# A change to a kernel

A Trainium2 kernel in raw Bass. Each change is traced through the code before it is run; then its result is given, and at the end why.

## The inputs

From the reference program:

~~~python
kernel_name = 'mk_gnn_resnorm_d2_gnn_r32_cf1a9b'
~~~

The reference program's inputs, by name, type and shape:

~~~text
x: float32 [3125, 128]
src: int32 [100000]
dst: int32 [100000]
L0_gnn_W_l0: float32 [128, 128]
L0_gnn_b_l0: float32 [128]
L0_gnn_W_r0: float32 [128, 128]
L0_gnn_W_l1: float32 [128, 128]
L0_gnn_b_l1: float32 [128]
L0_gnn_W_r1: float32 [128, 128]
L1_gnn_W_in: float32 [128, 256]
L1_gnn_b_in: float32 [256]
L1_gnn_router_W: float32 [3, 512, 8]
L1_gnn_router_b: float32 [3, 8]
L1_gnn_weak_W: float32 [3, 4, 256, 256]
L1_gnn_weak_b: float32 [3, 4, 256]
L1_gnn_strong_W1: float32 [3, 4, 256, 512]
L1_gnn_strong_b1: float32 [3, 4, 512]
L1_gnn_strong_W2: float32 [3, 4, 512, 256]
L1_gnn_strong_b2: float32 [3, 4, 256]
L1_gnn_conf_W: float32 [3, 256, 1]
L1_gnn_conf_b: float32 [3, 1]
L1_gnn_W_out: float32 [256, 128]
L1_gnn_b_out: float32 [128]
~~~

## The kernel

This version passes the check below. Parts that the changes do not touch are left out, as marked.

~~~python
from contextlib import ExitStack
import concourse.bass as bass
from concourse import mybir
from concourse.alu_op_type import AluOpType as ALU
ACT = mybir.ActivationFunctionType
F32 = mybir.dt.float32
F32R = mybir.dt.float32r
BF16 = mybir.dt.bfloat16
I32 = mybir.dt.int32
U32 = mybir.dt.uint32
EPE = mybir.EngineType.PE
EDVE = mybir.EngineType.DVE
EPOOL = mybir.EngineType.Pool
EACT = mybir.EngineType.Activation
P = 128
N = 3125
E = 100000
S = 25
CE = 125
C = E // CE
CP = 100
CJ = C // CP
W = 4
NW = S * P // W
WC = W * S
T = C + NW
G = 8
B16 = 16
RS = 8
GA = 4 * WC
PAD = 512 - GA
NOH = 4
NST = 2
EC = (NST + 1) * WC
FAR = 384
TP = 400
ABSENT_DST = 8000
# ... lines 38 to 44 left out
H = 256
# ... lines 46 to 60 left out
XW = 264
# ... lines 62 to 70 left out
def build(nc, x, src, dst, Wl0, bl0, Wr0, Wl1, bl1, Wr1, W_in, b_in, router_W, router_b, weak_W, weak_b,
          strong_W1, strong_b1, strong_W2, strong_b2, conf_W, conf_b, W_out, b_out, out):
    with ExitStack() as ctx:
# ... lines 74 to 79 left out
        psum = ctx.enter_context(nc.psum_tensor("psum", [P, 8, 512], F32))
# ... lines 81 to 90 left out
        used = [0, P]
        def carve(shape, dt, rows=P):
            n = 1
            for k in shape:
                n *= k
            cols = n * (1 if dt == BF16 else 2)
            a = arena[0:rows, used[0]:used[0] + cols]
            used[0] += cols
            assert used[0] <= 103900, used[0]
            a = a if dt == BF16 else a.bitcast(dt)
            names = "abcd"[:len(shape)]
            if len(shape) > 1:
                a = a.rearrange(f"p ({' '.join(names)}) -> p {' '.join(names)}", **dict(zip(names[1:], shape[1:])))
            return a
        adj = carve([NW * WC], BF16)
        build_from = used[0]
        zeros_b = carve([P], BF16)
        iota2 = carve([P, 2], BF16)
        lo_of = carve([T], BF16, CE)
        lead_of = carve([T // G * NST], BF16, CE)
        loc_of = carve([T // G * (G - NST)], BF16, CE)
        iota_e = carve([EC, 2], BF16)
        w_off = carve([T // G], I32, 1)
        w_rel = carve([T // G * (G - NST)], I32, 1)
        oh1 = carve([NOH, B16 // 2, P, 2], BF16, CE)
        wf = oh1[0:1].rearrange("p b n c z -> p (b n c z)")[:, 0:2 * T].bitcast(F32)
        first_w = carve([8, WC], BF16)
        tables_from = used[0]
        step_no = carve([T], F32)
        wdiff = carve([TP], F32, CE)
        iota_f = carve([P], F32)
        ones_b = carve([512], BF16)
        first = carve([4, CE], BF16, 1)
        last_w = carve([CJ], I32, CP)
# ... lines 125 to 130 stand in the diff
        used[0] = tables_from
        oh2 = carve([NOH, B16 // G * (G - NST) // 2, WC, 2], BF16, CE)
        ohe = carve([2, B16 // G, EC, 2], BF16, CE)
        assert tables_to <= used[0]
        EK = 2 * CJ * CE * 2
        used[0] = NW * WC - (5 * EK + 2 * CJ * TP)
        tail_from = used[0]
        edge_src = carve([2, CJ, CE], I32, CP)
# ... lines 139 to 144 stand in the diff
        used[0] = build_from
        ring = carve([NK, SK, BN], BF16)
        x_all_from = used[0]
        x_all = carve([S, D], F32)
        used[0] = x_all_from
        aggx = carve([BN], F32)
        xT = carve([BN], F32)
        st = carve([TB, 3, H], BF16)
        assert used[0] <= x_all_from + 2 * S * D
        used[0] = 0
        hs = carve([S, 3, H], BF16)
        recip = carve([S * P], F32)
        assert used[0] == S * 2 * H * 2
        halves = nc.alloc_sbuf_tensor_at("halves", [P, S, 2, H], F32R, offset=arena_at)
        weights_from = used[0]
        w1 = carve([3 * NS, 2, M], F32)
        w2 = carve([NS, FT, H], F32)
        weights_to = used[0]
        used[0] = weights_from
        w1f = carve([23 * 2 * M], F32)
        one_w = w1f[:, 20 * 2 * M:22 * 2 * M].rearrange("p (f n) -> p f n", f=FT)
        no_w = w1f[:, 22 * 2 * M:23 * 2 * M]
# ... lines 167 to 173 left out
        wl = [carve([D], F32) for _ in range(2)]
        wr = [carve([D], F32) for _ in range(2)]
        w_in = carve([H], F32)
        w_out = carve([2, D], F32)
        bl = [carve([D], F32) for _ in range(2)]
# ... lines 179 to 190 left out
        tabs = carve([6, SLOTS], I32, 1)
# ... lines 192 to 203 left out
        assert used[0] <= build_from, used[0]
        used[0] = weights_from
        h_new = nc.alloc_sbuf_tensor_at("h_new", [P, S, H], F32, offset=arena_at + 2 * used[0])
        used[0] += 2 * S * H
        assert used[0] <= weights_to
        used[0] = build_from
        ring3 = nc.alloc_sbuf_tensor_at("ring3", [P, 3, SK, BN], BF16, offset=arena_at + 2 * used[0])
        used[0] += 3 * SK * BN
        wide_b = nc.alloc_sbuf_tensor_at("wide_b", [P, SK, BN], F32R, offset=arena_at + 2 * used[0])
        assert used[0] + 2 * SK * BN == x_all_from
        wide_a = nc.alloc_sbuf_tensor_at("wide_a", [P, SK, BN], F32R, offset=arena_at + 2 * x_all_from)
        adj32 = (wide_a, wide_b)
        used[0] = build_from
# ... lines 217 to 221 left out
        assert used[0] <= x_all_from, used[0]
# ... lines 223 to 226 left out
        part_no = sb("part_no", [P, 1], F32)
# ... lines 228 to 242 left out
        zrow = sb("zrow", [P, XW], F32)
# ... lines 244 to 252 left out
        s_in = sem("edges_in"); s_const = sem("constants"); s_v = sem("vector_steps"); s_past = sem("chunks_past")
        s_gath = sem("keys_gathered"); s_tab = sem("offsets_ready"); s_lo = sem("sources_ready"); s_pad = sem("edges_padded")
        s_gread = sem("keys_read")
        s_oh1 = sem("source_one_hots"); s_oh2 = sem("window_one_hots"); s_ohe = sem("leading_one_hots"); s_step = sem("superstep_summed")
        s_stage = sem("first_window_staged"); s_wide = sem("new_windows_copied"); s_first = sem("first_window_added"); s_zero = sem("adjacency_zeroed")
# ... lines 258 to 272 left out
        s_zx = sem("sorted_rows_zeroed"); s_zrow = sem("zero_row_ready")
# ... lines 274 to 297 left out
        LJ = (CJ - 1) * CP * CE
# ... lines 299 to 320 left out
        def layout(eng, copy, ks):
            view = adj.rearrange("p (w s d) -> p s w d", s=S, d=W)
            NWB = BN // W
            def block_pieces(b, head=False):
                for k in ks:
                    if not head:
                        eng.wait_ge(s_dump[k], b * 16)
                    for s in range(SK):
                        ins = copy(ring[:, k, s].rearrange("p (w d) -> p w d", d=W),
                                   view[:, k * SK + s, bass.ds(b * NWB, NWB)])
                    ins.then_inc(s_rel[k], 1)
# ... lines 332 to 335 left out
        def _(sp):
            sp.wait_ge(s_pad, 2)
            for a, b in ((edge_src, src), (edge_dst, dst)):
                sp.dma_start(a[:, 0], b.rearrange("(j p e) -> p j e", p=CP, e=CE)).then_inc(s_in, 16)
                sp.dma_start(a[:, 1, 0:CJ - 1], b[CE:CE + LJ].rearrange("(j p e) -> p j e", p=CP, e=CE)).then_inc(s_in, 16)
                sp.dma_start(a[0:CP - 1, 1, CJ - 1], b[CE + LJ:E].rearrange("(p e) -> p e", e=CE)).then_inc(s_in, 16)
            for l in range(NL):
# ... lines 343 to 346 left out
                sp.dma_start(rbias[:, l, 0:NE], router_b[l:l + 1].broadcast_to((P, NE))).then_inc(s_wt, 16)
                sp.dma_start(rbias[:, l, NE:NE + 1], conf_b[l:l + 1].broadcast_to((P, 1))).then_inc(s_wt, 16)
# ... lines 349 to 352 left out
            sp.wait_ge(s_zrow, 1)
            for e in range(NE):
                n = CAP // P
                sp.dma_start(xs_d[e * CAP:(e + 1) * CAP].rearrange("(p r) c -> p (r c)", p=P).rearrange("p (n z) -> p n z", n=n),
                              zrow[:, :].unsqueeze(1).broadcast_to((P, n, XW))).then_inc(s_zx, 16)
            sp.dma_start(h_rows[P * S:P * S + SLOTS * M].rearrange("(p r) f -> p r f", p=P),
                         zrow[:, 0:H].unsqueeze(1).broadcast_to((P, SLOTS * M // P, H))).then_inc(s_zx, 16)
# ... lines 360 to 373 left out
            for o, i in ((bl[0], bl0), (bl[1], bl1), (b_outb, b_out), (b_inb, b_in)):
                sp.dma_start(o, i.unsqueeze(0).broadcast_to((P, i.shape[0]))).then_inc(s_wt, 16)
            def expert_weights(l):
# ... lines 377 to 381 left out
                sp.dma_start(b2[:, 0:NS], strong_b2[l:l + 1].broadcast_to((P, NS, H))).then_inc(s_wexp, 16)
# ... lines 383 to 476 left out
                for b in range(NB):
                    if p == 2 and b:
                        first_pieces(b)
                        expert_states(p, b)
                    elif p > 2:
                        for k in range(NK):
                            if b or k > 2:
                                expert_piece(p, b, k)
                        if b == 1:
                            sp.wait_ge(c_lo, len(UNITS) * (p - 2))
                            expert_weights(p - 2)
                        expert_states(p, b)
                slots_in(p)
                for u in range(len(UNITS)):
                    new_states_in(p, u)
                    if 3 <= u < 6 and p < 4:
                        expert_piece(p + 1, 0, u - 3)
            for b in range(NB):
                final_residual_in(b)
            sp.wait_ge(f_st[0], 16 * 3 + 16)
            sp.wait_ge(f_st[1], 16 * 2)
        @block.gpsimd
# ... lines 499 to 518 stand in the diff
                    w_off[0:1, bass.ds(i * RS, RS)], engines=(EPOOL,), min_val=0, max_val=(NW - G - 1) * WC,
                    skip_runtime_bounds_check_because="a window's offset")
                for u in range(RS):
                    pool.wait_ge(s_stage, i * RS + u + 1)
                    pool.wait_ge(s_wide, i * RS + u + 1)
                    pool.wait_ge(s_first, i * RS + u + 1)
                    a = adj[:, bass.ds(off[u], WC)]
                    pool.tensor_tensor(a, first_w[:, u % 8], a, ALU.add).then_inc(s_first, 1)
            with pool.Fori(0, T // G // RS) as i:
                adds(i)
            pool.memset(ones_s[:, :], 1.0).then_inc(s_prep, 1)
            pool.iota(eno[:, :], [[1, NE]], base=0, channel_multiplier=0, allow_small_or_imprecise_dtypes=True).then_inc(s_prep, 1)
            for l in range(NL):
                pool.memset(rw[:, l, 2:4, NE:NE + 1], 0.0).then_inc(s_prep, 1)
            pool.iota(cap0[:, :], [[CAP, NE]], base=0, channel_multiplier=0, allow_small_or_imprecise_dtypes=True).then_inc(s_prep, 1)
            pool.iota(nxt[:, :], [[CAP, NE]], base=0, channel_multiplier=0, allow_small_or_imprecise_dtypes=True).then_inc(s_prep, 1)
            pool.iota(slot_no[:, :], [[1, SLOTS]], base=0, channel_multiplier=0, allow_small_or_imprecise_dtypes=True).then_inc(s_prep, 1)
            pool.iota(fulls[:, :], [[M, 13]], base=0, channel_multiplier=0, allow_small_or_imprecise_dtypes=True).then_inc(s_prep, 1)
            pool.iota(row_no[:, :], [[P, 2]], base=0, channel_multiplier=1, allow_small_or_imprecise_dtypes=True).then_inc(s_prep, 1)
            pool.iota(spare[:, :, :], [[M, SLOTS], [P, 2]], base=P * S, channel_multiplier=1, allow_small_or_imprecise_dtypes=True).then_inc(s_prep, 1)
            pool.iota(goal[:, :], [[1, S]], base=0, channel_multiplier=S, allow_small_or_imprecise_dtypes=True).then_inc(s_prep, 1)
            pool.memset(sel[:, :, :], 0.0).then_inc(s_prep, 1)
            for l in range(NL):
                pool.memset(b1v[:, l, 0:NS, 2:FT], 0.0).then_inc(s_prep, 1)
            pool.wait_ge(s_first, T // G + 1)
            pool.wait_ge(s_wide, T // G + 1)
# ... lines 545 to 586 left out
                        pool.wait_ge(a_hst, 16 * NB)
                    elif j == 0:
                        pool.wait_ge(a_ldh, 16 * NB * (p - 2))
                    J = slot(p, j)
                    if J:
                        pool.wait_ge(b_sc[(J - 1) % 2], 32 * ((J - 1) // 2 + 1))
                    for h in range(2):
                        pool.wait_ge(b_yr, 2 * J + h + 1)
                        pool.indirect_dma_start(h_rows, bass.IndirectOffsetOnAxis(ap=idx[:, j % 2, h:h + 1], axis=0), ybuf[:, j % 2, h], None,
                                                compute_op=ALU.add).then_inc(b_sc[j % 2], 16)
            for b in range(NB):
                pool.wait_ge(f_done, b + 1)
                last = b == NB - 1
                n0, m = b * BN, TB - 1 if last else TB
                pool.dma_start(out[n0:n0 + m * P].rearrange("(t p) d -> p t d", p=P), rfin[b % 2][:, 0:m]).then_inc(f_st[b % 2], 16)
                if last:
                    pool.dma_start(out[(S - 1) * P:N], rfin[b % 2][0:N - (S - 1) * P, TB - 1]).then_inc(f_st[b % 2], 16)
        @block.vector
        def _(v):
            v.nop().then_inc(s_aggf, 1)
            v.nop().then_inc(s_fd, 2)
            n = [0]
            def link(ins):
# ... lines 610 to 619 stand in the diff
            link(v.tensor_scalar(key_a[:], edge_src[:], 7, 2, ALU.logical_shift_right, ALU.logical_shift_left))
            link(v.tensor_scalar(key_b[:], edge_dst[:], 3, None, ALU.bitwise_and))
            link(v.tensor_tensor(key_a[:], key_a[:], key_b[:], ALU.bitwise_or))
            link(v.tensor_tensor(delta[:, 1], key_a[:, 1], key_a[:, 0], ALU.subtract))
            link(v.tensor_copy(first[:, 1], key_a[0:1, 0, 0]))
            link(v.tensor_scalar(key_a[:], edge_dst[:], 5, 3, ALU.logical_shift_right, ALU.logical_shift_left))
            link(v.tensor_tensor(delta[:, 2], key_a[:, 1], key_a[:, 0], ALU.subtract))
            link(v.tensor_copy(first[:, 2], key_a[0:1, 0, 0]))
            link(v.tensor_scalar(key_a[:], edge_dst[:], 2, 7, ALU.logical_shift_right, ALU.bitwise_and))
            link(v.scalar_tensor_tensor(delta[:, 3], key_a[:, 1], 1.0, key_a[:, 0], ALU.add, ALU.subtract))
            link(v.tensor_copy(first[:, 3], key_a[0:1, 0, 0]))
            link(v.tensor_scalar(last_w[:, :], edge_dst[:, 0, :, CE - 1], 2, None, ALU.logical_shift_right))
            link(v.tensor_tensor(chunk_end[:, :], last_w[:, :], chunk_no[:, :], ALU.add))
            def compare(m):
                if m >= 2:
                    v.wait_ge(s_gath, m - 1)
                for j in range(CJ):
                    ins = v.tensor_scalar(past[:, m % 2, j], step_no[0:CP, m * TP:(m + 1) * TP], chunk_end[:, j:j + 1], None, ALU.is_gt)
                ins.then_inc(s_past, 1)
            link(v.memset(passed[:, 0:1], -1.0))
            compare(0)
            for m in range(T // TP):
                t0 = m * TP
                if m + 1 < T // TP:
                    compare(m + 1)
                v.wait_ge(s_gath, m + 1)
                h = 4 * (m % 2)
                link(v.tensor_tensor(wdiff[:, :], psum[0:CE, h, 0:TP], step_no[0:CE, t0:t0 + TP], ALU.subtract))
                link(v.scalar_tensor_tensor(wdiff[:, :], wdiff[:, :], 512.0, psum[0:CE, h + 1, 0:TP], ALU.mult, ALU.add))
                by_step = wdiff.rearrange("p (u z) -> p u z", z=G)
                chunks = psum[0:CE, h + 3, 0:TP].rearrange("p (u z) -> p u z", z=G)
                nu, u0 = TP // G, m * (TP // G)
                v.tensor_scalar(loc_of[:, u0 * (G - NST):(u0 + nu) * (G - NST)].rearrange("p (u z) -> p u z", z=G - NST), by_step[:, :, NST:G], -1.0, float(P), ALU.max, ALU.min)
                v.tensor_copy(passed[:, 1:nu + 1], chunks[:, :, G - 1])
                link(v.tensor_scalar(lead_far, by_step[:, :, 0:NST], -float(FAR), float(FAR), ALU.max, ALU.min))
                link(v.tensor_tensor(lead, passed[:, 0:nu].unsqueeze(2).broadcast_to((CE, nu, NST)), chunks[:, :, 0:NST], ALU.subtract))
                v.tensor_copy(passed[:, 0:1], passed[:, nu:nu + 1])
# ... lines 657 to 672 stand in the diff
                shape = (CE, n // 2, cols, 2)
                every = iotas[0:CE, 0:cols].unsqueeze(1).broadcast_to(shape)
                v.tensor_tensor(oh, every, keys.rearrange("p (n o z) -> p n o z", z=2, o=1).broadcast_to(shape), ALU.is_equal).then_inc(ready, 1)
            def one_hots(i, q):
                n = k * (G - NST)
                one_hot(oh2[:, q], iota2, loc_of[:, bass.ds(i * (NOH * n) + q * n, n)], n, WC, s_oh2)
                one_hot(oh1[:, q], iota2, lo_of[:, bass.ds(i * (NOH * B16) + q * B16, B16)], B16, P, s_oh1)
            def leading_one_hots(i, q):
                n = k * NST
                one_hot(ohe[:, q % 2], iota_e, lead_of[:, bass.ds(i * (NOH * n) + q * n, n)], n, EC, s_ohe)
            def batches(i, head=False):
                for q in range(NOH):
                    if not head:
                        v.wait_ge(s_step, i * (NOH * k) + (q + 1 - NOH) * k)
                    one_hots(i, q)
                    if not head or q >= 2:
                        v.wait_ge(s_step, i * (NOH * k) + (q - 1) * k)
                    leading_one_hots(i, q)
            v.wait_ge(s_lo, T // TP)
            v.wait_ge(s_const, 8)
            batches(0, head=True)
            with v.Fori(1, T // B16 // NOH) as i:
                batches(i)
            v.wait_ge(s_first, T // G + 1)
            v.wait_ge(s_wide, T // G + 1)
# ... lines 698 to 702 left out
            for t0, t1 in ((0, 20), (20, 25)):
                xs = x_all[:, t0:t1]
                r = rest[:, 0:t1 - t0]
                link(v.tensor_copy(hs[:, t0:t1, 0, 0:D], xs))
                link(v.tensor_tensor(r, xs, hs[:, t0:t1, 0, 0:D], ALU.subtract))
                link(v.tensor_copy(hs[:, t0:t1, 1, 0:D], r))
                link(v.tensor_tensor(hs[:, t0:t1, 2, 0:D], r, hs[:, t0:t1, 1, 0:D], ALU.subtract))
# ... lines 710 to 714 left out
            for p in range(2):
                def one_block(b):
                    steps = [0]
                    def do(ins):
                        steps[0] += 1
                        ins.then_inc(s_v, 1)
# ... lines 721 to 724 left out
                    def taken(ins):
                        ins.then_inc(s_fd, 1)
# ... lines 727 to 735 left out
                    for h in range(2):
                        v.wait_ge(s_agg, at(AGG_BANKS, p, b, (2 if p == 0 else 0) + h + 1))
                        v.tensor_tensor(half(aggT[:, 0], h), psum[:, h, 0:HN], recip[:, bass.ds(b * BN + h * HN, HN)],
                                        ALU.mult).then_inc(s_aggf, 1)
                    res = hblk[:, :, 0:D] if p == 0 else rblk
                    for k, (t0, t1) in enumerate(GROUPS):
                        u = tmp[:, t0:t1, 0:D]
                        v_in = item(k)[:, 0:(t1 - t0) * D].rearrange("p (t d) -> p t d", d=D)
                        taken(v.tensor_tensor(u, v_in, bl[p].unsqueeze(1).broadcast_to((P, t1 - t0, D)), ALU.add))
# ... lines 745 to 755 left out
                def split(r, width, do):
                    u = tmp[:, :, 0:width]
                    do(v.tensor_copy(st[:, :, 0, 0:width], r))
                    do(v.tensor_tensor(u, r, st[:, :, 0, 0:width], ALU.subtract))
                    do(v.tensor_copy(st[:, :, 1, 0:width], u))
                    do(v.tensor_tensor(st[:, :, 2, 0:width], u, st[:, :, 1, 0:width], ALU.subtract))
                def layernorm(b, do, k):
                    for t in range(TB):
                        ins = v.bn_stats(bs[:, t], rblk[:, t])
                    do(ins)
                    v.memset(ex[:, 1], LN_EPS)
                    for t in range(TB):
                        ins = v.bn_aggr(ba[:, t], bs[:, t])
                    do(ins)
# ... lines 770 to 773 left out
                    for t in range(TB):
                        ins = v.tensor_scalar(rblk[:, t], rblk[:, t], ba[:, t, 0:1], rr[:, 0, t:t + 1], ALU.subtract, ALU.mult)
                    do(ins)
# ... lines 777 to 779 left out
            def step(ins):
                m[0] += 1
                ins.then_inc(s_v2, 1)
# ... lines 783 to 785 left out
            step(v.tensor_tensor(upto[:, :, :], eno[:, :].unsqueeze(2).broadcast_to((P, NE, NE)), eno[:, :].unsqueeze(1).broadcast_to((P, NE, NE)), ALU.is_ge))
            v.tensor_copy(binm[:, :, :], binc[:, :].unsqueeze(2).broadcast_to((P, 2, P))).then_inc(s_wcv, 1)
# ... lines 788 to 794 left out
            def wide_t(a):
                return a.unsqueeze(2).broadcast_to((P, TB, NE))
            def positions(p, b):
                i = blk(p, b)
                v.wait_ge(a_rank, i + 1)
                step(v.tensor_tensor(rk[:, :, :], psum[:, 7, P:P + TB * NE].rearrange("p (t e) -> p t e", e=NE),
                                     nxt[:, :].unsqueeze(1).broadcast_to((P, TB, NE)), ALU.add))
# ... lines 802 to 805 left out
                v.tensor_tensor(one, gt[:, :, :], rk[:, :, :], ALU.mult)
                step(v.tensor_tensor(two, gu[:, :, :], rk[:, :, :], ALU.mult))
# ... lines 808 to 813 left out
                step(v.tensor_copy(pay[:, :, :, H + 1], goal[:, b * TB:(b + 1) * TB].unsqueeze(1).broadcast_to((P, 2, TB))))
                v.nop().then_inc(a_pos, 1)
            def logits(p, b):
# ... lines 817 to 820 left out
                if p == 2:
# ... lines 822 to 824 left out
                    v.tensor_tensor(mixed, hin[:, :].unsqueeze(2).broadcast_to((P, TB, NE + 1)), bag[:, :].unsqueeze(1).broadcast_to((P, TB, NE + 1)), ALU.mult)
                    step(v.tensor_tensor(la, lp, rb0[:, :].unsqueeze(1).broadcast_to((P, TB, NE + 1)), ALU.add))
                    step(v.tensor_tensor(la, la, mixed, ALU.add))
                else:
                    step(v.tensor_tensor(la, lp, rbias[:, l:l + 1].broadcast_to((P, TB, NE + 1)), ALU.add))
                v.nop().then_inc(a_logf, 1)
            def choose(p, b):
                i = blk(p, b)
                v.tensor_scalar(ex[:, 1], lg[:, :, NE], -1.0, 87.0, ALU.mult, ALU.min)
                for t in range(TB):
                    ins = v.max(mx[:, t], lg[:, t, 0:NE])
                step(ins)
                v.tensor_tensor(ex[:, 0], mx[:, :, 1], mx[:, :, 0], ALU.subtract)
                for t in range(TB):
                    ins = v.max_index(ix[:, t], mx[:, t], lg[:, t, 0:NE])
                step(ins)
                v.nop().then_inc(a_ex, 1)
                every = eno[:, :].unsqueeze(1).broadcast_to((P, TB, NE))
# ... lines 843 to 849 left out
                step(v.tensor_tensor(g12[:, 0], rr[:, 0], rr[:, 1], ALU.mult))
                step(v.tensor_tensor(g12[:, 1], g12[:, 0], ee[:, 0], ALU.mult))
            def aggregates(p, b):
                i = blk(p, b)
                if p > 2:
                    for t in range(TB):
                        v.wait_ge(e_part, (i - NB) * TB + t + 1)
                        v.scalar_tensor_tensor(tmp[:, t], psum[:, t, 0:H], rcol[:, b * TB + t:b * TB + t + 1], tmp[:, t], ALU.mult, ALU.add).then_inc(a_sumf, 1)
                    return
                for q in range(2):
                    h = q
                    v.wait_ge(a_sum, sums_before(i) + q + 1)
                    v.tensor_tensor(half(aggx, h), psum[:, q, 0:HN], recip[:, b * BN + h * HN:b * BN + (h + 1) * HN], ALU.mult).then_inc(a_sumf, 1)
            def groups(b):
# ... lines 864 to 866 left out
                for g, (t0, t1) in enumerate(PAIRS):
                    v.wait_ge(a_grp, 6 * i + g + 1)
                    v.tensor_tensor(hblk[:, t0:t1], psum[:, 4 + g, 0:(t1 - t0) * H].rearrange("p (t f) -> p t f", f=H),
                                    b_inb.unsqueeze(1).broadcast_to((P, t1 - t0, H)), ALU.add).then_inc(a_grpf, 1)
# ... lines 871 to 874 left out
                for g, (t0, t1) in enumerate(PAIRS):
                    v.wait_ge(a_grp, 6 * i + g + 4)
                    for t in range(t0, t1):
                        ins = v.scalar_tensor_tensor(pay[:, 0, t, 0:H], b_inb, hin[:, t:t + 1], psum[:, 4 + g, (t - t0) * H:(t - t0 + 1) * H], ALU.mult, ALU.add)
                    ins.then_inc(a_grpf, 1)
                v.wait_ge(a_grpf, 6 * i + 6)
                v.nop().then_inc(a_pay0, 1)
            def per_slot(a, width):
                return a.unsqueeze(2).broadcast_to((P, a.shape[1], width))
            def per_expert(a, n):
                return a.unsqueeze(1).broadcast_to((P, n, NE))
            run, fill, ends, taken, size = (cnt[:, k] for k in range(5))
            expert, first_of, off, held, rows, u, strong, w = (tj[:, k] for k in range(8))
            def table_counts(early):
                step(v.tensor_tensor(run, nxt[:, :], cap0[:, :], ALU.subtract))
                if early:
                    step(v.tensor_scalar(size, run, float(1 - M), None, ALU.add))
                else:
                    step(v.scalar_tensor_tensor(run, taken, -float(M), run, ALU.mult, ALU.add))
                over = wide[:, 0, 0:NE * 13].rearrange("p (e n) -> p e n", n=13)
                step(v.tensor_tensor(over, (size if early else run).unsqueeze(2).broadcast_to((P, NE, 13)), fulls[:, :].unsqueeze(1).broadcast_to((P, NE, 13)), ALU.is_gt))
                step(v.tensor_reduce(fill, over, AX, ALU.add))
                sums = wide[:, 1, 0:NE * NE].rearrange("p (e n) -> p e n", n=NE)
                step(v.tensor_tensor(sums, upto[:, :, :], fill.unsqueeze(1).broadcast_to((P, NE, NE)), ALU.mult))
                step(v.tensor_reduce(ends, sums, AX, ALU.add))
                if early:
                    step(v.tensor_tensor(size, fill, ends, ALU.subtract))
                    step(v.tensor_scalar(size, size, float(EARLY), 0.0, ALU.add, ALU.max))
                    step(v.tensor_tensor(taken, size, fill, ALU.min))
            def table_experts(early):
# ... lines 905 to 907 left out
                step(v.tensor_tensor(past_e, per_slot(slot_no[:, 0:n], NE), per_expert(ends, n), ALU.is_ge))
                step(v.tensor_reduce(expert[:, 0:n], past_e, AX, ALU.add))
                step(v.tensor_tensor(prod, past_e, per_expert(fill, n), ALU.mult))
                step(v.tensor_reduce(first_of[:, 0:n], prod, AX, ALU.add))
                step(v.tensor_tensor(off[:, 0:n], slot_no[:, 0:n], first_of[:, 0:n], ALU.subtract))
                step(v.tensor_tensor(past_e, per_expert(eno[:, :], n), per_slot(expert[:, 0:n], NE), ALU.is_equal))
                step(v.tensor_tensor(prod, past_e, per_expert(run, n), ALU.mult))
                step(v.tensor_reduce(held[:, 0:n], prod, AX, ALU.add))
                if not early:
                    step(v.tensor_tensor(prod, past_e, per_expert(taken, n), ALU.mult))
                    step(v.tensor_reduce(rows[:, 0:n], prod, AX, ALU.add))
            def table_places(p, early):
# ... lines 920 to 924 left out
                step(v.scalar_tensor_tensor(left, off_n, -float(M), held[:, 0:n], ALU.mult, ALU.add))
                step(v.tensor_tensor(valid[:, some], per_slot(left, 2), row_no[:, :].unsqueeze(1).broadcast_to((P, n, 2)), ALU.is_gt))
                step(v.tensor_tensor(lost[:, some], valid[:, some], spare[:, some], ALU.mult))
                step(v.tensor_tensor(lost[:, some], spare[:, some], lost[:, some], ALU.subtract))
                if not early:
                    step(v.tensor_tensor(off_n, off_n, rows_n, ALU.add))
                step(v.tensor_scalar(u_n, off_n, float(M), None, ALU.mult))
                step(v.scalar_tensor_tensor(u_n, e_n, float(CAP), u_n, ALU.mult, ALU.add))
                step(v.tensor_scalar(tabs[0:1, 0, some], u_n[0:1], float(NE * CAP - M), None, ALU.min))
                step(v.tensor_scalar(e_n, e_n, float(NE - 1), None, ALU.min))
                step(v.tensor_scalar(strong_n, e_n, float(NS), None, ALU.is_ge))
                step(v.scalar_tensor_tensor(u_n, e_n, -16.0, strong_n, ALU.add, ALU.mult))
                step(v.scalar_tensor_tensor(u_n, u_n, 8.0, e_n, ALU.add, ALU.add))
                step(v.tensor_scalar(tabs[0:1, 1, some], u_n[0:1], 512.0, None, ALU.mult))
                step(v.tensor_scalar(u_n, e_n, 2.0, -29.0, ALU.mult, ALU.add))
                step(v.tensor_tensor(u_n, u_n, strong_n, ALU.mult))
                step(v.tensor_scalar(tabs[0:1, 2, some], u_n[0:1], 22.0, 512.0, ALU.add, ALU.mult))
                step(v.scalar_tensor_tensor(w_n, e_n, -8.0, strong_n, ALU.add, ALU.mult))
                step(v.tensor_scalar(tabs[0:1, 3, some], w_n[0:1], 10.0, float(FT * H), ALU.add, ALU.mult))
                step(v.tensor_scalar(tabs[0:1, 4, some], w_n[0:1], 4.0, float(H), ALU.add, ALU.mult))
                step(v.tensor_scalar(tabs[0:1, 5, some], e_n[0:1], float(FT), float(l * NE * FT), ALU.mult, ALU.add))
                v.nop().then_inc(b_tab, 1)
            def slots(p):
# ... lines 948 to 963 left out
                for j in range(SLOTS):
# ... lines 965 to 972 left out
                    step(v.tensor_tensor(idf[:, j % 2], xsl[:, J % 3, :, H + 1], valid[:, j], ALU.mult))
# ... lines 974 to 982 left out
                    for h in range(2):
# ... lines 984 to 986 left out
                        v.tensor_scalar(ybuf[:, j % 2, h], ybuf[:, j % 2, h], xsl[:, J % 3, h, H:H + 1], None, ALU.mult).then_inc(b_yr, 1)
            def low_half(p, u):
                t0, t1 = UNITS[u]
                v.wait_ge(c_hi, len(UNITS) * (p - 2) + u + 1)
                v.tensor_tensor(halves[:, t0:t1, 1], h_new[:, t0:t1], halves[:, t0:t1, 0].bitcast(F32), ALU.subtract).then_inc(c_lo, 1)
            def final(b):
                r = rfin[b % 2]
                for k, (t0, t1) in enumerate(GROUPS):
                    v.wait_ge(f_out, 2 * b + k + 1)
                    v.tensor_tensor(tmp[:, t0:t1, 0:D], psum[:, 6 + k, 0:(t1 - t0) * D].rearrange("p (t d) -> p t d", d=D),
                                    b_outb.unsqueeze(1).broadcast_to((P, t1 - t0, D)), ALU.add).then_inc(f_outf, 1)
# ... lines 998 to 1000 left out
                for t in range(TB):
                    ins = v.bn_stats(bs[:, t], r[:, t])
                step(ins)
                v.memset(ex[:, 1], LN_EPS)
                for t in range(TB):
                    ins = v.bn_aggr(ba[:, t], bs[:, t])
                step(ins)
# ... lines 1008 to 1011 left out
                for t in range(TB):
                    ins = v.tensor_scalar(r[:, t], r[:, t], ba[:, t, 0:1], rr[:, 0, t:t + 1], ALU.subtract, ALU.mult)
                step(ins)
                v.nop().then_inc(f_done, 1)
            for p in range(2, 5):
                step(v.tensor_copy(nxt[:, :], cap0[:, :]))
                for b in range(NB):
                    if b and p > 2:
                        logits(p, b - 1)
                        choose(p, b - 1)
                    if b:
                        positions(p, b - 1)
                    if b == NB - 1:
                        table_counts(early=True)
                        table_experts(early=True)
                        table_places(p, early=True)
                    aggregates(p, b)
                    if p == 2 and b < NB - 1:
                        logits(p, b)
                        groups(b)
                        choose(p, b)
                slots(p)
                if p < 4:
                    for k in range(len(UNITS)):
                        low_half(p, k)
                else:
                    for b in range(NB):
                        final(b)
# ... lines 1040 to 1050 stand in the diff
                    skip_runtime_bounds_check_because="a window's offset")
                for u in range(RS):
                    banks = psum[:, u % 4 * 2:u % 4 * 2 + 2]
                    act.wait_ge(s_step, i * RS + u + 1)
                    if not head or u >= 8:
                        act.wait_ge(s_first, i * RS + u - 6)
                    act.copy(first_w[:, u % 8], banks[:, 0, 0:WC]).then_inc(s_stage, 1)
                    act.wait_ge(s_wide, i * RS + u + 1)
                    act.copy(adj[:, bass.ds(off[u] + WC, G * WC)].rearrange("p (b n) -> p b n", b=2), banks[:, :, WC:WC + GA]).then_inc(s_wide, 1)
            supersteps(0, head=True)
            with act.Fori(1, T // G // RS) as i:
                supersteps(i)
            act.wait_ge(s_first, T // G + 1)
            act.wait_ge(s_wide, T // G + 1)
            layout(act, act.copy, (1, 3))
            act.wait_ge(s_xsp, 1)
            act.nop().then_inc(s_fa, 2)
            for p in range(2):
                def one_block(b):
                    for k, (t0, t1) in enumerate(GROUPS):
                        act.wait_ge(s_ta, at(ACT_ITEMS, p, b, k + 1))
                        act.copy(hT[:, 0, t0 * P:t1 * P], psum[:, 4 + k, 0:(t1 - t0) * P]).then_inc(s_fa, 1)
                    if p == 1:
# ... lines 1074 to 1077 left out
            def turned(p, b):
                i = blk(p, b)
                if p == 2:
                    for g, (t0, t1) in enumerate(GROUPS):
                        act.wait_ge(a_turn, turns_before(i) + g + 1)
                        act.copy(xT[:, t0 * P:t1 * P], psum[:, 4 + g, 0:(t1 - t0) * P]).then_inc(a_turnf, 1)
                    return
                for f in range(4):
                    for g, (t0, t1) in enumerate(GROUPS):
                        act.wait_ge(a_turn, turns_before(i) + 2 * f + g + 1)
                        act.copy(turned_all[:, f, t0 * P:t1 * P], psum[:, 5 + g, 0:(t1 - t0) * P]).then_inc(a_turnf, 1)
            def widen(p, b, k):
# ... lines 1090 to 1097 left out
                act.copy(adj32[m % 2][:, :, :], ring3[:, m % 3]).then_inc(e_conv, 1)
# ... lines 1099 to 1107 left out
            def rows(p, b):
                i = blk(p, b)
                if p == 2:
                    act.wait_ge(a_pay0, b + 1)
                    act.copy(pay[:, 1, :, 0:H], pay[:, 0, :, 0:H]).then_inc(a_pay, 1)
# ... lines 1113 to 1115 left out
                act.copy(pay[:, 0, :, 0:H], tmp)
                act.copy(pay[:, 1, :, 0:H], tmp).then_inc(a_pay, 1)
            def high_half(p, u):
                t0, t1 = UNITS[u]
                act.wait_ge(c_in[u], 16 * (p - 1))
                act.copy(halves[:, t0:t1, 0], h_new[:, t0:t1]).then_inc(c_hi, 1)
            def slots(p):
                for j in range(SLOTS):
# ... lines 1124 to 1129 left out
                    act.copy(xsT[:, j % 2].rearrange("p f n -> p (f n)"), psum[:, 4, 0:2 * M]).then_inc(b_xT, 1)
# ... lines 1131 to 1133 left out
            for p in range(2, 5):
# ... lines 1135 to 1149 left out
                            widen(p, b, 4)
                        else:
                            for k in range(2, NK):
                                widen(p, b, k)
                        if b + 1 < NB:
                            widen(p, b + 1, 0)
                    low_sums(p, NB - 1)
                    turned(p, NB - 1)
                    rows(p, NB - 1)
                    exponents(p, NB - 1)
                slots(p)
                if p < 4:
                    for u in range(len(UNITS)):
                        high_half(p, u)
                        if u == 3 or u == 4:
                            widen(p + 1, 0, u - 3)
                else:
                    for b in range(NB):
                        for f in range(2):
                            for g, (t0, t1) in enumerate(GROUPS):
                                act.wait_ge(f_turn, 4 * b + 2 * f + g + 1)
                                act.copy(hT[:, f, t0 * P:t1 * P], psum[:, 4 + g, 0:(t1 - t0) * P]).then_inc(f_turnf, 1)
                        act.wait_ge(f_ex, b + 1)
# ... lines 1173 to 1178 stand in the diff
                    pe.wait_ge(s_gread, m - 1)
                    pe.wait_ge(s_lo, m - 1)
                h = 4 * (m % 2)
                for o, keys in ((h, (2, 3)), (h + 1, (1,)), (h + 2, (0,))):
                    for k in keys:
                        pe.matmul(psum[0:CE, o, 0:TP], first[0:1, k], ones_b[0:1, 0:TP], start=(k == keys[0]), stop=False)
                        for j in range(CJ):
                            pe.matmul(psum[0:CE, o, 0:TP], delta[:, k, j], past[:, m % 2, j], start=False, stop=(j == CJ - 1 and k == keys[-1]))
                for j in range(CJ):
                    mm = pe.matmul(psum[0:CE, h + 3, 0:TP], ones_b[0:CP, 0:CE], past[:, m % 2, j], start=(j == 0), stop=(j == CJ - 1))
# ... lines 1189 to 1195 stand in the diff
                    if q % 2 == 0:
                        n = 2 * k * (G - NST)
                        _, rel = nc.values_load_multi_w_load_instructions(
                            w_rel[0:1, bass.ds(i * (NOH // 2 * n) + q // 2 * n, n)], engines=(EPE,), min_val=0, max_val=G * WC + PAD,
                            skip_runtime_bounds_check_because="a window's offset in its superstep")
                    pe.wait_ge(s_oh1, i * NOH + q + 1)
                    pe.wait_ge(s_oh2, i * NOH + q + 1)
                    pe.wait_ge(s_ohe, i * NOH + q + 1)
                    for g in range(k):
                        u = q * k + g
                        bank = psum[:, u % 4 * 2:u % 4 * 2 + 2].rearrange("p b n -> p (b n)")
                        if not head or u >= 4:
                            pe.wait_ge(s_wide, i * RS + u - 2)
                        pe.matmul(bank[:, 512:514], zeros_b[:, :], zeros_b[:, 0:2], start=True, stop=False, skip_group_check=True)
                        for z in range(G):
                            n = (g * G + z) // 2
                            if z < NST:
                                cols = (z + 2) * WC
                                pe.matmul(bank[:, 0:cols], oh1[:, q, n, :, z % 2], ohe[:, q % 2, g, 0:cols, z], start=(z == 0), stop=False, skip_group_check=True)
                                continue
                            mm = pe.matmul(bank[:, bass.ds(rel[(q % 2 * k + g) * (G - NST) + z - NST], WC)], oh1[:, q, n, :, z % 2],
                                           oh2[:, q, (g * (G - NST) + z - NST) // 2, :, z % 2], start=False, stop=(z == G - 1), skip_group_check=True)
                        mm.then_inc(s_step, 1)
            for o in range(8):
# ... lines 1220 to 1225 stand in the diff
            pe.wait_ge(s_xsp, 1)
            pe.wait_ge(s_wt, 16 * (NL * (8 + 2 * NS) + 1 + 10))
            pe.wait_ge(s_prep, 14 + 2 * NL)
            for p in range(2):
                def one_block(b):
                    def summed(k, h, s):
                        for part in range(3):
                            mm = pe.matmul(psum[:, h, 0:HN], hs[:, k * SK + s, part, 0:P], half(ring[:, k, s], h),
                                           start=(k == 0 and s == 0 and part == 0), stop=(k == NK - 1 and s == SK - 1 and part == 2))
                        return mm
                    def counted(k, h, s):
                        return pe.matmul(psum[:, 2 + h, 0:HN], ones_s[:, :], half(ring[:, k, s], h),
                                         start=(k == 0 and s == 0), stop=(k == NK - 1 and s == SK - 1))
                    pe.wait_ge(s_aggf, at(AGG_BANKS, p, b, 1))
                    for k in range(NK):
                        pe.wait_ge(s_ring[k], (b + NB * p + 1) * 16)
                        if p:
                            pe.wait_ge(s_hs[k], 16 * p)
                        if k < NK - 1:
                            for s in range(SK):
                                for h in range(2):
                                    mm = summed(k, h, s)
# ... lines 1248 to 1293 left out
            def ranks(p, b):
# ... lines 1295 to 1299 left out
                for t in range(TB):
                    mm = pe.matmul(psum[:, 7, P + (t + 1) * NE:P + (TB + 1) * NE], ones_s[:, :],
                                   sel[:, t:t + 1].broadcast_to((P, TB - t, NE)), start=False, stop=(t == TB - 1), skip_group_check=True)
# ... lines 1303 to 1518 left out
~~~

## The check

Each version is built for the chip and then run in the instruction-level simulator with its race detector on. The run must end, and the outputs must be finite and agree with the reference within bounds. A version can fail by a data race, a semaphore race, a deadlock, NaN or inf, wrong values, a read of memory that it has not written, or a refusal by the build. The simulator fills memory that was never written with NaN and refuses most reads of bytes that still belong to an earlier tile.

## Change 1, to the kernel above

~~~diff
--- before.py
+++ after.py
@@ -125,6 +125,7 @@
         chunk_no = carve([CJ], I32, CP)
         chunk_end = carve([CJ], F32, CP)
         passed = carve([TP // G + 1], F32, CE)
+        prior = carve([TP // G + 1], F32, 1)
         lead = carve([TP // G, NST], F32, CE)
         lead_far = carve([TP // G, NST], F32, CE)
         tables_to = used[0]
@@ -139,6 +140,7 @@
         edge_dst = carve([2, CJ, CE], I32, CP)
         key_a = carve([2, CJ, CE], I32, CP)
         key_b = carve([2, CJ, CE], I32, CP)
+        deltas_from = used[0]
         delta = carve([4, CJ, CE], BF16, CP)
         past = carve([2, CJ, TP], BF16, CP)
         assert used[0] == NW * WC
@@ -499,20 +501,15 @@
         def _(pool):
             pool.memset(zrow[:, :], 0.0).then_inc(s_zrow, 1)
             pool.nop().then_inc(s_first, 1)
-            pool.memset(edge_src[:, 1], 0).then_inc(s_pad, 1)
-            pool.memset(edge_dst[:, 1], ABSENT_DST).then_inc(s_pad, 1)
+            pool.iota(iota_f[:, :], [[1, P]], base=0, channel_multiplier=0, allow_small_or_imprecise_dtypes=True).then_inc(s_const, 1)
+            pool.iota(part_no[:, :], [[0, 1]], base=0, channel_multiplier=1, allow_small_or_imprecise_dtypes=True).then_inc(s_const, 1)
+            pool.memset(zeros_b[:, :], 0.0).then_inc(s_const, 1)
+            pool.memset(ones_b[:, :], 1.0).then_inc(s_const, 1)
             pool.iota(chunk_no[:, :], [[CP, CJ]], base=0, channel_multiplier=1).then_inc(s_const, 1)
             pool.iota(step_no[:, :], [[1, T]], base=0, channel_multiplier=0, allow_small_or_imprecise_dtypes=True).then_inc(s_const, 1)
             pool.iota(iota2[:, :, :], [[1, P], [0, 2]], base=0, channel_multiplier=0, allow_small_or_imprecise_dtypes=True).then_inc(s_const, 1)
-            pool.iota(iota_f[:, :], [[1, P]], base=0, channel_multiplier=0, allow_small_or_imprecise_dtypes=True).then_inc(s_const, 1)
-            pool.memset(ones_b[:, :], 1.0).then_inc(s_const, 1)
-            pool.iota(part_no[:, :], [[0, 1]], base=0, channel_multiplier=1, allow_small_or_imprecise_dtypes=True).then_inc(s_const, 1)
-            pool.memset(zeros_b[:, :], 0.0).then_inc(s_const, 1)
             pool.iota(iota_e[:, :, :], [[1, EC], [-WC, 2]], base=-WC, channel_multiplier=0, allow_small_or_imprecise_dtypes=True).then_inc(s_const, 1)
-            pool.memset(adj[:, 0:tail_from].bitcast(I32), 0).then_inc(s_zero, 1)
-            pool.wait_ge(s_gath, T // TP)
-            pool.memset(adj[:, tail_from:NW * WC].bitcast(I32), 0).then_inc(s_zero, 1)
-            pool.wait_ge(s_zero, 2)
+            pool.wait_ge(s_zero, 3)
             pool.wait_ge(s_tab, 1)
             def adds(i):
                 _, off = nc.values_load_multi_w_load_instructions(
@@ -610,10 +607,14 @@
                 n[0] += 1
                 ins.then_inc(s_v, 1)
                 v.wait_ge(s_v, n[0])
-            v.wait_ge(s_in, 96)
-            v.wait_ge(s_const, 7)
+            v.memset(edge_src[96:CP, 1, CJ - 1], 0).then_inc(s_pad, 1)
+            v.memset(edge_dst[96:CP, 1, CJ - 1], ABSENT_DST).then_inc(s_pad, 1)
+            v.wait_ge(s_const, 2)
             link(v.tensor_scalar(ident[:, :], iota_f, part_no[:, 0:1], None, ALU.is_equal))
             link(v.tensor_scalar(tri[:, :], iota_f, part_no[:, 0:1], None, ALU.is_gt))
+            v.memset(prior[:, 0:1], 0.0)
+            v.wait_ge(s_const, 6)
+            v.wait_ge(s_in, 96)
             link(v.tensor_scalar(key_a[:], edge_src[:], 127, None, ALU.bitwise_and))
             link(v.tensor_tensor(delta[:, 0], key_a[:, 1], key_a[:, 0], ALU.subtract))
             link(v.tensor_copy(first[:, 0], key_a[0:1, 0, 0]))
@@ -657,16 +658,19 @@
                 link(v.scalar_tensor_tensor(lead_of[:, u0 * NST:(u0 + nu) * NST].rearrange("p (u z) -> p u z", z=NST), lead, float(WC), lead_far, ALU.mult, ALU.add))
                 link(v.scalar_tensor_tensor(wf[:, t0:t0 + TP], psum[0:1, h + 3, 0:TP], -1.0, step_no[0:1, t0:t0 + TP], ALU.mult, ALU.add))
                 v.nop().then_inc(s_gread, 1)
-            w4 = wf[:, :].rearrange("o (s g) -> o s g", g=G)
-            base = step_no[0:1, 0:T // G]
-            v.memset(base[:, 0:1], 0.0)
-            link(v.tensor_copy(base[:, 1:T // G], w4[:, 0:T // G - 1, G - 1]))
-            v.tensor_scalar(w_off[:, :], base, float(WC), None, ALU.mult)
-            link(v.tensor_tensor(w4, w4, base.unsqueeze(2).broadcast_to((1, T // G, G)), ALU.subtract))
-            link(v.tensor_scalar(step_no[0:1, 0:T], wf[:, :], 5.0, float(PAD), ALU.is_ge, ALU.mult))
-            pads = step_no[0:1, 0:T].rearrange("o (s g) -> o s g", g=G)
-            v.scalar_tensor_tensor(w_rel[:, :].rearrange("o (s g) -> o s g", g=G - NST), w4[:, :, NST:G], float(WC), pads[:, :, NST:G], ALU.mult, ALU.add).then_inc(s_tab, 1)
-            v.wait_ge(s_zero, 2)
+                w4 = wf[:, t0:t0 + TP].rearrange("o (s g) -> o s g", g=G)
+                link(v.tensor_copy(prior[:, 1:nu + 1], w4[:, :, G - 1]))
+                v.tensor_scalar(w_off[:, u0:u0 + nu], prior[:, 0:nu], float(WC), None, ALU.mult)
+                later = w4[:, :, NST:G]
+                link(v.tensor_tensor(later, later, prior[:, 0:nu].unsqueeze(2).broadcast_to((1, nu, G - NST)), ALU.subtract))
+                v.tensor_copy(prior[:, 0:1], prior[:, nu:nu + 1])
+                pads = wdiff[0:1, 0:nu * (G - NST)].rearrange("o (s g) -> o s g", g=G - NST)
+                link(v.tensor_scalar(pads, later, 5.0, float(PAD), ALU.is_ge, ALU.mult))
+                ins = v.scalar_tensor_tensor(w_rel[:, u0 * (G - NST):(u0 + nu) * (G - NST)].rearrange("o (s g) -> o s g", g=G - NST), later, float(WC), pads, ALU.mult, ALU.add)
+                if m < T // TP - 1:
+                    link(ins)
+                else:
+                    ins.then_inc(s_tab, 1)
             v.wait_ge(s_tab, 1)
             k = B16 // G
             def one_hot(oh, iotas, keys, n, cols, ready):
@@ -1040,11 +1044,18 @@
         @block.scalar
         def _(act):
             act.nop().then_inc(s_wide, 1)
+            def cleared(a, b):
+                n = (b - a) // 400
+                act.copy(adj[:, a:b].bitcast(F32).rearrange("p (n z) -> p n z", z=200), zrow[:, 0:200].unsqueeze(1).broadcast_to((P, n, 200))).then_inc(s_zero, 1)
+            act.wait_ge(s_zrow, 1)
+            cleared(0, tail_from)
+            act.wait_ge(s_past, 1)
+            cleared(tail_from, deltas_from)
             for m in range(T // TP):
                 act.wait_ge(s_gath, m + 1)
                 act.copy(lo_of[:, m * TP:(m + 1) * TP], psum[0:CE, 4 * (m % 2) + 2, 0:TP]).then_inc(s_lo, 1)
+            cleared(deltas_from, NW * WC)
             act.wait_ge(s_tab, 1)
-            act.wait_ge(s_zero, 2)
             def supersteps(i, head=False):
                 _, off = nc.values_load_multi_w_load_instructions(
                     w_off[0:1, bass.ds(i * RS, RS)], engines=(EACT,), min_val=0, max_val=(NW - G - 1) * WC,
@@ -1173,6 +1184,9 @@
                         act.activation(ee[:, 0], ex[:, 0], ACT.Sqrt).then_inc(f_exd, 1)
         @block.tensor
         def _(pe):
+            pe.wait_ge(s_const, 4)
+            for _ in range(64):
+                pe.matmul(psum[:, 7, :], zeros_b[:, :], ones_b[:, :], start=True, stop=True)
             for m in range(T // TP):
                 pe.wait_ge(s_past, m + 1)
                 if m >= 2:
@@ -1189,7 +1203,6 @@
                 mm.then_inc(s_gath, 1)
             pe.wait_ge(s_gread, T // TP)
             pe.wait_ge(s_lo, T // TP)
-            pe.wait_ge(s_tab, 1)
             k = B16 // G
             def supersteps(i, head=False):
                 for q in range(NOH):
@@ -1220,6 +1233,7 @@
                 for c in range(4):
                     pe.matmul(psum[:, o, c * P:(c + 1) * P], zeros_b[:, :], zeros_b[:, :], start=True, stop=False, skip_group_check=True)
             pe.wait_ge(s_const, 8)
+            pe.wait_ge(s_tab, 1)
             supersteps(0, head=True)
             with pe.Fori(1, T // B16 // NOH) as i:
                 supersteps(i)
~~~

### Trace

1. The diff, hunk by hunk:
 - `prior` is carved in the tables, F32, 51 columns on 1 row.
 - `deltas_from` records the arena offset after `key_b`.
 - Pool: the edge memsets go, `s_const` increments are reordered, the adj memsets go, and Pool waits for `s_zero` 3.
 - Vector: memsets on partitions 96..99 with `s_pad`, waits on `s_const` of 2 then 6, and `prior` zeroed.
 - Vector: `w_off`/`w_rel` move into the `m` loop, pads live in `wdiff`, and the `s_zero` wait goes.
 - Scalar: three `cleared` copies from `zrow` to adj, incrementing `s_zero`; its own `s_zero` wait goes.
 - Tensor: 64 matmuls into bank 7 after `s_const` 4; the `s_tab` wait moves later.

2. Sizes. T = 800 + 800 = 1600, TP = 400, so m = 0..3; nu = 50. Tables in bf16 columns: step_no 3200, wdiff 800, iota_f 256, ones_b 512, first 500, last_w, chunk_no and chunk_end 16 each, passed 102, prior 102, lead 200, lead_far 200; 5920 in all. oh2 takes 4*6*100*2 = 4800 and ohe 2*2*300*2 = 2400; 7200 in all. `assert tables_to <= used[0]` holds, and the arena maximum from oh2/ohe does not move.

3. Clear ranges. EK = 4000, tail_from = 80000 - (20000 + 6400) = 53600. Four EK pieces end at 69600 = deltas_from; delta takes 4000 and past 6400, ending at 80000. n = 53600//400 = 134, 16000//400 = 40, 10400//400 = 26, each exact. Each view is n x 200 F32. zrow has 264 columns, so `zrow[:, 0:200]` fits; Pool writes it and increments `s_zrow`, which scalar awaits. A ScalarE SBUF-to-SBUF copy is legal. The whole matrix is covered.

4. Does the edge data arrive intact? `sp.wait_ge(s_pad, 2)` is met by the two vector memsets. DMAs write `a[:, 0]`, `a[:, 1, 0:7]` and `a[0:99, 1, 7]`; LJ = 87500 and the last has 100000 - 125 - 87500 = 12375 = 99*125 elements. Only partition 99 of the last chunk is not loaded, and the memset over 96..99 covers it with 0 and 8000. Partitions 96..98 are overwritten by DMA after the memset. Vector reads after `s_in` 96, six DMAs of 16, so that total requires every one. Nothing is left unwritten.

5. `s_const` order: iota_f 1, part_no 2, zeros_b 3, ones_b 4, chunk_no 5, step_no 6, iota2 7, iota_e 8. ident and tri use iota_f and part_no: 2 suffices. chunk_end uses chunk_no and compare uses step_no: 6 suffices. iota2 and iota_e are read after `v.wait_ge(s_const, 8)`. Could an increment overtake an earlier Pool instruction? The Trainium skill's GPSIMD page says an instruction completes only when all eight cores have finished, and each core takes instructions in turn, so completion of number 4 implies 1 to 3. Closed.

6. Does the middle clear (53600..69600) hit live edges or keys? Scalar waits `s_past` 1, the last instruction of `compare(0)`. Before it, every read or write of edge_src, edge_dst, key_a and key_b is a `link`, including last_w; the edge DMAs are behind `s_in` 96. compare itself uses step_no, chunk_end and past. past starts at 73600, outside the range. No later line touches keys. It closes on `act.wait_ge(s_past, 1)`.

7. Last clear (69600..80000: delta, past). The loop has waited `s_gath` 4, carried by the last matmul of m = 3. The TensorE page says matmuls complete in program order, so all reads are done. Vector's last write of past is compare(3), awaited by the tensor engine through `s_past` 4. Closed. The first clear touches 0..53600, which no temporary uses.

8. Scalar's own clears against its later adj copies, with the wait gone. Clears one and two precede the lo_of copies on strict FIFO ScalarE; tensor waits `s_lo` 4 before its supersteps and scalar waits `s_step` 1, so both have finished before the first wide copy. Superstep 0 has offset 0 and writes columns 100..899. The third clear is not awaited there, but does not overlap. At superstep 1 scalar waits `s_wide` 2, its own copy queued after the third clear, so that clear has finished by FIFO. Pool waits `s_zero` 3 before its first add. Ordered.

9. Vector's removed `s_zero` wait: its next writes are oh2, oh1 and ohe, none in adj. oh2/ohe overlay first, ones_b, step_no, wdiff and prior. Tensor's last reads of first and ones_b end before `s_gath` 4, which vector has awaited; Pool's table writes end by `s_const` 8; scalar reads no table. oh1 overlays wf, and wf's last read is the instruction with `s_tab`, awaited. Later vector use of adj comes after `s_first` and `s_wide` 201, behind all zeroing.

10. New arithmetic, m = 0. wf is linked. `prior[:, 1:51]` takes w at z = 7 for 50 supersteps, linked; prior[0] = 0 was memset many links earlier. w_off[0:50] = prior[0:50]*100. `later` (z = 2..7) subtracts prior, linked, after the copy of z = 7. Then prior[0] takes prior[50], an absolute value; the reads by w_off and the subtraction are behind the link. pads = (later >= 5)*112, and w_rel = later*100 + pads. The old formulas give the same numbers for z >= 2; the old subtraction at z = 0, 1 fed nothing stored. m = 1 writes w_off[50:100] and w_rel[300:600]; m = 3 ends at 200 and 1200, the full sizes.

11. wdiff as scratch: 300 of 400 columns on partition 0. The unlinked loc_of read of wdiff precedes linked instructions in strict FIFO. The next m overwrites wdiff only after `link(ins)`; at m = 3 `s_tab` follows. The prior[0] copy is unlinked, but the pads link completes it before the next trip. w_off at m = 3 is unlinked and precedes the `s_tab` instruction in FIFO.

12. `s_gread` is still raised after the linked wf instruction, the last PSUM read of a trip; the new lines read only SBUF. Number of links changes n[0]; the printed `link` counts itself. The waits inside `do` are left out, so any dependence of theirs on that count cannot be read.

13. Tensor warm-up: zeros_b [128,128] by ones_b [128,512], both bf16 and full height, gives [128,512] fp32 in bank 7, exactly one bank. Both are awaited by `s_const` 4. Bank 7 is next written at m = 1 with `start=(j == 0)` and read after `s_gath` 2; no printed engine reads PSUM earlier. No bank conflict.

14. Tensor's `s_tab`: the eight-bank matmuls need only psum readers finished, given by `s_gread` 4 and `s_lo` 4, plus zeros_b. `w_rel` is loaded inside `supersteps`, after the moved `pe.wait_ge(s_tab, 1)`. Data cannot be stale.

15. Cycles: Pool's constants, vector's pads, SP's loads, vector's compare(0), scalar's clears, tensor's m = 0 and the rest depend only forwards. Scalar delays `s_lo` 1 until two clears end; tensor m = 2 then waits but nothing feeds back into the clears. No deadlock.

16. Weighing: no fault was found. The riskiest access is scalar's clear of the tail while vector and tensor are still using delta and past; it closes on `s_past` 1 for the keys and `s_gath` 4 for the rest. What remains is the same-engine ordering of the third clear and the unprinted `s_v` users. The forecast is a pass.

Verdict before the run: it passes the check (chance of passing: 86 in 100).

### Result

The version passed the check. It also gave the right result on a Trainium2 chip.

## Why change 1 passed

A near version failed with a data race:

~~~text
RaceCondition: Serialization hazard (Pool instruction with Q7 core 6 writing SBUF partitions 96-111 then Pool instruction with Q7 core 0 writing SBUF partitions 96-111): the earlier instruction is Pool instruction #5 and engine Pool is only synchronized with Pool instructions through #4 when the current instruction issues; two Q7 cores both reading, or both writing, the same 16 SBUF partitions at the same time can corrupt data and hang the Pool engine (seen on trn2 hardware). Make the Pool engine wait for the earlier instruction's completion before it issues the current one.
Earlier instruction:
[cut]
~~~

From that version to this one:

~~~diff
--- before.py
+++ after.py
@@ -502,6 +502,4 @@
             pool.memset(zrow[:, :], 0.0).then_inc(s_zrow, 1)
             pool.nop().then_inc(s_first, 1)
-            pool.memset(edge_src[96:CP, 1, CJ - 1], 0).then_inc(s_pad, 1)
-            pool.memset(edge_dst[96:CP, 1, CJ - 1], ABSENT_DST).then_inc(s_pad, 1)
             pool.iota(iota_f[:, :], [[1, P]], base=0, channel_multiplier=0, allow_small_or_imprecise_dtypes=True).then_inc(s_const, 1)
             pool.iota(part_no[:, :], [[0, 1]], base=0, channel_multiplier=1, allow_small_or_imprecise_dtypes=True).then_inc(s_const, 1)
@@ -610,4 +608,6 @@
                 ins.then_inc(s_v, 1)
                 v.wait_ge(s_v, n[0])
+            v.memset(edge_src[96:CP, 1, CJ - 1], 0).then_inc(s_pad, 1)
+            v.memset(edge_dst[96:CP, 1, CJ - 1], ABSENT_DST).then_inc(s_pad, 1)
             v.wait_ge(s_const, 2)
             link(v.tensor_scalar(ident[:, :], iota_f, part_no[:, 0:1], None, ALU.is_equal))
@@ -668,5 +668,7 @@
                 link(v.tensor_scalar(pads, later, 5.0, float(PAD), ALU.is_ge, ALU.mult))
                 ins = v.scalar_tensor_tensor(w_rel[:, u0 * (G - NST):(u0 + nu) * (G - NST)].rearrange("o (s g) -> o s g", g=G - NST), later, float(WC), pads, ALU.mult, ALU.add)
-                if m == T // TP - 1:
+                if m < T // TP - 1:
+                    link(ins)
+                else:
                     ins.then_inc(s_tab, 1)
             v.wait_ge(s_tab, 1)
~~~

The easiest place to break was padding the absent edges. Only partition 99 of the last chunk stays unloaded, so the change shrinks two full-height fills to `edge_src[96:CP, 1, CJ - 1]` and `edge_dst[96:CP, 1, CJ - 1]`, which start at partition 96.

The near version issued them on Pool, after `pool.memset(zrow[:, :], 0.0)` with only a `pool.nop()` between. Cores are counted from the operand's start partition. Core 6 therefore writes partitions 96-111 of `zrow`, and core 0 writes the memset at 96. No wait stood between them. The message names core 6 then core 0 on 96-111; its instructions are cut, so `zrow` then `edge_src` is the likely pair.

The deciding rule comes from the message: two Q7 cores must not both write the same 16 partitions unless Pool waits. The GPSIMD page adds that consecutive Pool instructions are no barrier between cores.

Here `v.memset(edge_src[96:CP, 1, CJ - 1], 0).then_inc(s_pad, 1)` and its twin run on Vector, so the printed opening Pool fills and iotas all start at partition 0. The kernel before the change was protected the same way: `edge_src[:, 1]` starts at 0. Data order holds through `sp.wait_ge(s_pad, 2)` and `v.wait_ge(s_in, 96)`. The repair also adds `link(ins)` on Vector for every trip but the last; the message says nothing about that line.

The trace in hindsight. The forecast was right. Steps 4, 6, 7 and 8 decided it: padding, the key clear behind `s_past`, the last clear behind `s_gath`, and the order of clears and adds. The sizes recount correctly: 53600, 69600, 80000, and 134, 40 and 26 rows.

Step 13 is false in "no printed engine reads PSUM earlier". Before `s_gath` 2, Vector and Scalar already read banks 0 to 3 after `s_gath` 1; none reads bank 7, so its conclusion stands.

Step 4 took the memsets as Vector's and never tested their start at 96; step 5 treated Pool only by completion order. The core overlap that the near version hit was thus missed. Step 6 is false in that every write of the edge arrays is a `link`: the two `v.memset` fills are not. They are ordered by `s_pad`, which SP awaits before the edge DMAs, so its conclusion stands. Step 12 rested on the left-out `do` lines; the passing run settles that doubt for the simulator.

To carry over. When a fill is narrowed to partitions that do not start at 0, check which engine issues it: on Pool, its cores are counted from that start, so it needs a wait or an explicit drain against neighbouring Pool instructions whose other cores write the same 16 partitions.
